# A change to a kernel

A Trainium2 kernel in raw Bass. Each change is traced through the code before it is run; then its result is given, and at the end why.

## The inputs

From the reference program:

~~~python
kernel_name = 'mk_adaln_d1_jaxref_r4_26d60f'
~~~

The reference program's inputs, by name, type and shape:

~~~text
L0_attn_X: float32 [2, 1024, 512]
L0_attn_W_in: float32 [512, 1536]
L0_attn_b_in: float32 [1536]
L0_attn_W_out: float32 [512, 512]
L0_attn_b_out: float32 [512]
L0_attn_gamma: float32 [512]
L0_attn_beta: float32 [512]
L0_ffn_gate_w: float32 [512, 8]
L0_ffn_w_gate: float32 [8, 512, 352]
L0_ffn_w_up: float32 [8, 512, 352]
L0_ffn_w_down: float32 [8, 352, 512]
L0_ffn_sw_gate: float32 [512, 704]
L0_ffn_sw_up: float32 [512, 704]
L0_ffn_sw_down: float32 [704, 512]
L0_c: float32 [2, 512]
L0_wmod: float32 [512, 3072]
~~~

## The kernel

This version passes the check below. Parts that the changes do not touch are left out, as marked.

~~~python
import numpy as np
import concourse.bass as bass
from concourse import mybir
from contextlib import ExitStack
F32, F32R, I32 = mybir.dt.float32, mybir.dt.float32r, mybir.dt.int32
ALU, ACT, AX = mybir.AluOpType, mybir.ActivationFunctionType, mybir.AxisListType
P = 128
B, S, D = 2, 1024, 512
T = B * S
NT = T // P
NB = NT // B
GT = 4
GN = GT * P
NG = T // GN
DC = D // P
# ... lines 16 to 37 left out
def build(nc, X, W_in, b_in, W_out, b_out, gamma, beta, gate_w, w_gate, w_up, w_down,
# ... lines 39 to 44 left out
    ctx = ExitStack()
    with ctx:
        ctx.enter_context(nc.allow_non_contiguous_dma(reason="vectors of a few hundred values"))
        def sem(name):
            return ctx.enter_context(nc.semaphore(name))
        def region(stack):
            return lambda name, shape, dt=F32: stack.enter_context(nc.sbuf_tensor(name, shape, dt))
        sb = region(ctx)
        with ExitStack() as r_phase:
            al = region(r_phase)
# ... lines 55 to 57 left out
        with ExitStack() as start:
            al = region(start)
# ... lines 60 to 62 left out
        with ExitStack() as r_phase:
            ew1 = region(r_phase)("ew1", [P, 2, EW], F32R)
        with ExitStack() as a_phase:
            al = region(a_phase)
            wqT = al("wqT", [P, DC, D])
            with ExitStack() as raw_phase:
                al2 = region(raw_phase)
# ... lines 70 to 73 left out
            junk = al("junk", [P, D])
# ... lines 75 to 87 left out
        pairs4 = sb("pairs4", [P, 1], F32R)
# ... lines 89 to 114 left out
        wc = sb("wc", [P, 2, 2, CT])
        begin = sb("begin", [P, 5])
        wt_hi = sb("wt_hi", [P, 2, NT, 1], F32R)
        with ExitStack() as r_phase:
            al = region(r_phase)
            gtR = al("gtR", [P, 2, NR, CAP], F32R)
            y = al("y", [P, CT, D])
            gsel = al("gsel", [P, CT, D])
            ht1 = al("ht1", [P, 2, DC, CAP], F32R)
        with ExitStack() as kv_phase:
            wkv = region(kv_phase)("wkv", [P, 2, 2, DC, D], F32R)
        with ExitStack() as y_phase:
            mw = region(y_phase)("mw", [P, B, 2, DC, D], F32R)
        sd = sb("sd", [P, 2, NS, D], F32R)
        xrow = sb("xrow", [P, 2, D])
        srow = sb("srow", [P, 2, D])
        with ExitStack() as a_phase:
            al = region(a_phase)
            xring = al("xring", [P, GT, D])
            with ExitStack() as kv_phase:
                al2 = region(kv_phase)
                ksb = al2("ksb", [P, 2, D])
                tq = al2("tq", [P, 2, D])
                with ExitStack() as first_phase:
                    al3 = region(first_phase)
                    brow = al3("brow", [1, 3 * D])
                    scw = al3("scw", [P, DC, B, Q4 // B])
# ... lines 142 to 147 stand in the diff
            bh = al("bh", [P, B, D], F32R)
            rows = al("rows", [P, GT, D])
            tmp = al("tmp", [P, DC, GN])
            with ExitStack() as m_phase:
                m32 = region(m_phase)("m32", [P, DC, D])
            stage = al("stage", [P, 2, 2 * D])
            with ExitStack() as one_hot_phase:
                al2 = region(one_hot_phase)
                hot_row = al2("hot_row", [P, HOTS, P], F32R)
                hot_col = al2("hot_col", [P, HOTS, 3, COLS], F32R)
                iota_c = al2("iota_c", [P, COLS])
                id1 = al2("id1", [P, NT])
            hx = al("hx", [P, GT, D])
        with ExitStack() as s_phase:
            al = region(s_phase)
            gtS = al("gtS", [P, 2, NS, GN], F32R)
            with ExitStack() as routing:
                al2 = region(routing)
                upper = al2("upper", [P, P])
                iota8 = al2("iota8", [P, NT, E])
                sc = al2("sc", [P, NT, E])
                eq = al2("eq", [P, NT, E])
                oh = al2("oh", [P, 2, NT, E])
                both = al2("both", [P, NT, E])
                within = al2("within", [P, NT, E])
                upto = al2("upto", [P, 3, NT, E])
                mx = al2("mx", [P, 2, NT, 1])
# ... lines 175 to 183 left out
        turned = lg[:, :, :].rearrange("p t e -> p (t e)")
        wt, rr, sl, wt_lo = [turned[:, 2 * NT * i:2 * NT * (i + 1)].rearrange("p (k t o) -> p k t o", k=2, o=1)
                             for i in range(4)]
        early = slots[:, 0:2, :].rearrange("p s (h n) -> p (s h) n", h=2)
        rawkv = [slots[:, 2 + i, :].rearrange("p (k n) -> p k n", k=DC) for i in range(2)]
        cos, sin = slots[:, 0, 0:S], slots[:, 0, S:2 * S]
        MOD_SLOT = (2, 3, 1, 0)
        bank = [ctx.enter_context(nc.psum_tensor(f"bank{i}", [P, GN], F32)) for i in range(8)]
        T_BANKS, K_BANKS, V_BANKS, W_BANK, MISC_BANK = (0, 1), (2, 4), (3, 5), 6, 7
        M_BANKS, H_BANKS = ((0, 1, 2, 3), (4, 5, 0, 1)), (7, 6)
        Y_BANKS, T2_BANKS, LG_BANK, PART_BANK = (2, 3), (6, 7), 1, 0
        GATE_BANKS, UP_BANKS, DOWN_BANKS, RT_BANKS = (2, 4), (3, 5), (6, 7), (0, 1)
        def s_down_bank(t):
            return bank[(6, 7, 0)[t % 3] if t < NT - GT else (6, 7)[t % 2]]
        consts, marks = sem("consts"), sem("marks")
        c_in, small_in, brow_in = sem("c_in"), sem("small_in"), sem("brow_in")
        early_in = [sem(f"early_in{k}") for k in range(DC)]
        kv_in = [sem(f"kv_in{i}") for i in range(2)]
        table_in, gw_in, wq_in, wo_in = sem("table_in"), sem("gw_in"), sem("wq_in"), sem("wo_in")
        bias_in, bout_in = sem("bias_in"), sem("bout_in")
        mod_in = [sem(f"mod_in{k}") for k in range(DC)]
        x_in = [sem(f"x_in{j}") for j in range(GT)]
        piece_in = [sem(f"piece_in{i}") for i in range(2)]
        mod_rows, mod_out = sem("mod_rows"), sem("mod_out")
        ga_in, sb_in, cb_in, gb_in = sem("ga_in"), sem("sb_in"), sem("cb_in"), sem("gb_in")
        dve_step, pool_step = sem("dve_step"), sem("pool_step")
        sc_ready, first_mm, first_row, spread_mm = sem("sc_ready"), sem("first_mm"), sem("first_row"), sem("spread_mm")
# ... lines 211 to 216 stand in the diff
        ve2_ready, rs2_ready, z_ready = sem("ve2_ready"), sem("rs2_ready"), sem("z_ready")
        t_mm, t_hi, t_lo = sem("t_mm"), sem("t_hi"), sem("t_lo")
        k_mm, v_mm, k_copied, k_sq, v_sq = sem("k_mm"), sem("v_mm"), sem("k_copied"), sem("k_sq"), sem("v_sq")
        multiplied, turned_kv, w_ready, w_mm = sem("multiplied"), sem("turned_kv"), sem("w_ready"), sem("w_mm")
        arow_ready, a_ready, wo_hi, wo_lo = sem("arow_ready"), sem("a_ready"), sem("wo_hi"), sem("wo_lo")
        swq_hi, swq_lo, mk_mm, m32_ready = sem("swq_hi"), sem("swq_lo"), sem("mk_mm"), sem("m32_ready")
        m_hi, m_lo, h_mm, h32_ready = sem("m_hi"), sem("m_lo"), sem("h_mm"), sem("h32_ready")
        bh_hi, bh_ready, st_ready = sem("bh_hi"), sem("bh_ready"), sem("st_ready")
        xh_ready, y_mm, x2_ready = sem("xh_ready"), sem("y_mm"), sem("x2_ready")
        ve3_ready, rs3_ready, h2_ready = sem("ve3_ready"), sem("rs3_ready"), sem("h2_ready")
        x2_out = [sem(f"x2_out{j}") for j in range(GT)]
        h2_out = [sem(f"h2_out{j}") for j in range(GT)]
        t2_mm, t2_hi, t2_lo, lg_mm = sem("t2_mm"), sem("t2_hi"), sem("t2_lo"), sem("lg_mm")
        parts_mm, parts_read = sem("parts_mm"), sem("parts_read")
        hi_done, lo_done = sem("hi_done"), sem("lo_done")
        hot_ready, hot_mm = sem("hot_ready"), sem("hot_mm")
        pad_in, tab_ready = sem("pad_in"), sem("tab_ready")
        lg_ready, exp_ready = sem("lg_ready"), sem("exp_ready")
        both_ready, rank_mm, rank_read = sem("both_ready"), sem("rank_mm"), sem("rank_read")
        slots_ready, loops_ready, cols_ready = sem("slots_ready"), sem("loops_ready"), sem("cols_ready")
        s_gu_mm, s_silu, s_mul, s_hi, s_lo = sem("s_gu_mm"), sem("s_silu"), sem("s_mul"), sem("s_hi"), sem("s_lo")
        s_down_mm, s_row = sem("s_down_mm"), sem("s_row")
        x2_in = [sem(f"x2_in{i}") for i in range(2)]
        s_out = [sem(f"s_out{i}") for i in range(2)]
        ew_in = [sem(f"ew_in{q}") for q in range(3)]
        ew_hi, ew_lo = sem("ew_hi"), sem("ew_lo")
        gi_ready, si_ready, picked_in = sem("gi_ready"), sem("si_ready"), sem("picked_in")
# ... lines 244 to 256 left out
        def tokens(t, part):
            j = t % GT
            return xt[:, t // GT, part, :, j * P:(j + 1) * P]
# ... lines 260 to 423 left out
        def _(pool):
# ... lines 425 to 443 left out
            def token_weight(t):
                pool.wait_ge(v_sq, t + 1)
# ... lines 446 to 503 left out
            def scatter(u, par):
                pool.tensor_copy(si[:, par, :], tab[:, bass.ds(u * CT, CT)]).then_inc(si_ready, 1)
                pool.wait_ge(si_ready, u + 1)
                for j in range(CT):
                    pool.wait_ge(y_ready, CT * u + j + 1 + 1)
                    pool.nop(nofuse=True)
                    pool.indirect_dma_start(out=out, out_offset=bass.IndirectOffsetOnAxis(ap=si[:, par, j:j + 1], axis=0),
                                            in_=y[:, j, :], in_offset=None, compute_op=ALU.add).then_inc(y_out, 16)
# ... lines 512 to 526 left out
                for par in range(2):
                    gather(2 * i + par + 2, par)
                    scatter(2 * i + par, par)
            for par in range(2):
                scatter(final + par, par)
        @block.scalar
        def _(act):
            def split_hi(n):
                arrived(act, n)
                for dst, src in split_views(n, 0):
                    last = nc.scalar.activation(dst, src, ACT.Copy)
                last.then_inc(hi_done, 1)
            def weights_hi(i):
                act.wait_ge(kv_in[i], 32)
                for k in range(DC):
                    nc.scalar.activation(wkv[:, 0, i, k, :], rawkv[i][:, k, :], ACT.Copy,
                                         scale=gb_col[:, 0, k:k + 1]).then_inc(w_hi, 1)
            def bias_row_hi(i):
                act.wait_ge(bias_mm, i + 1)
                nc.scalar.activation(bkv[:, i, :], bank[(W_BANK, MISC_BANK)[i]][:, :], ACT.Copy).then_inc(bias_hi, 1)
            def normed(t):
                act.wait_ge(rs2_ready, t + 1)
                if t >= 2:
                    act.wait_ge(t_mm, t - 1)
                nc.scalar.activation(hx[:, 2 + t % 2, :], hx[:, t % 2, :], ACT.Identity, bias=nm2[:, t:t + 1],
                                     scale=rs[:, 1, t:t + 1]).then_inc(z_ready, 1)
            def tokens_hi(t):
                act.wait_ge(t_mm, t + 1)
# ... lines 555 to 569 stand in the diff
                act.wait_ge(k_sq, t + 1)
                act.wait_ge(multiplied, t + 1)
                nc.scalar.activation(junk[:, :], bank[V_BANKS[t % 2]][:, :], ACT.Square,
                                     accum_out=nrm[:, t, 1:2]).then_inc(v_sq, 1)
            def read_misc(name):
                n = MISC.index(name)
                src = bank[W_BANK if name == "cos_a" else MISC_BANK][:, :]
                act.wait_ge(misc_mm, n + 1)
                if name == "s1":
                    last = nc.scalar.activation(bc_s[:, 1, :], src, ACT.Copy)
                elif name[0] == "q":
                    last = nc.scalar.activation(wqT[:, int(name[1]), :], src, ACT.Copy)
                else:
                    half = slice(0, GT) if name[-1] == "a" else slice(GT, NB)
                    src = src.rearrange("p (t f) -> p t f", t=GT)
                    if name[0] == "s":
                        last = nc.scalar.activation(cs[:, half, 0, :], src, ACT.Copy, scale=2.0)
                    else:
                        last = nc.scalar.activation(cs[:, half, 1, :], src, ACT.Identity, bias=ones[:, 0:1], scale=-2.0)
                last.then_inc(misc_read, 1)
            def a_rows(b):
                act.wait_ge(w_mm, NB * (b + 1))
                nc.scalar.activation(arow[:, b, :], bank[W_BANK][:, b * ROT:(b + 1) * ROT], ACT.Copy).then_inc(arow_ready, 1)
            def scaled_q(b, k):
                act.wait_ge(a_ready, b + 1)
                if b:
                    act.wait_ge(mk_mm, k + 1)
                elif k == 0:
                    act.wait_ge(misc_mm, MISC.index("qbias") + 1)
                    act.wait_ge(wo_lo, DC)
                nc.scalar.activation(swq[:, 0, k, :], wqT[:, k, :], ACT.Copy, scale=a_col[:, b, k:k + 1]).then_inc(swq_hi, 1)
            act.wait_ge(c_in, 16 * B)
            nc.scalar.activation(scT[:, :, :], cT[:, :, :], ACT.Silu)
            nc.scalar.activation(scw[:, :, :, :], cT[:, :, :].unsqueeze(3).to_broadcast([P, DC, B, Q4 // B]),
                                 ACT.Silu).then_inc(sc_ready, 1)
            act.wait_ge(first_mm, 1)
            nc.scalar.activation(mrow[:, 0, :], bank[MISC_BANK][:, :], ACT.Copy).then_inc(first_row, 1)
            act.wait_ge(spread_mm, 1)
            nc.scalar.activation(bc_s[:, 0, :], bank[K_BANKS[0]][:, :], ACT.Copy).then_inc(s0_ready, 1)
            act.wait_ge(small_in, 16 * 2)
            weights_hi(0)
            normed(0)
            tokens_hi(0)
            bias_row_hi(0)
            weights_hi(1)
            bias_row_hi(1)
            normed(1)
            act.wait_ge(sincos, 1)
            nc.scalar.activation(sin, sin, ACT.Square).then_inc(sinsq, 1)
            for t in range(NT):
                if t:
                    for name in SLOT_B.get(t - 1, ()):
                        if name not in BY_VECTOR:
                            read_misc(name)
# ... lines 624 to 630 stand in the diff
                for name in SLOT_A.get(t, ()):
                    read_misc(name)
                if t + 2 < NT:
                    normed(t + 2)
                if t in (7, 8):
                    act.wait_ge(wo_in, 32)
                    for k in (2 * (t - 7), 2 * (t - 7) + 1):
                        nc.scalar.activation(wo[:, 0, k, :], rawo[:, k, :], ACT.Copy).then_inc(wo_hi, 1)
                if NB + 2 <= t < NB + 2 + DC:
                    scaled_q(0, t - NB - 2)
            v_square(NT - 1)
            a_rows(1)
            for k in range(DC):
                scaled_q(1, k)
            def m_block_hi(b, i):
                act.wait_ge(m32_ready, DC * b + i + 1)
                nc.scalar.activation(mw[:, b, 0, i, :], m32[:, i, :], ACT.Copy).then_inc(m_hi, 1)
            def x_normed(t):
                n = NT + t
                act.wait_ge(x_in[n % GT], 16 * (n // GT + 1))
                nc.scalar.activation(xring[:, n % GT, :], xring[:, n % GT, :], ACT.Identity, bias=nm1[:, t:t + 1],
                                     scale=rs[:, 0, t:t + 1]).then_inc(xh_ready, 1)
            def tokens2_hi(t):
                g, j = t // GT, t % GT
                act.wait_ge(t2_mm, t + 1)
                if g and j == 0:
                    act.wait_ge(parts_mm, g)
                src = chunked(bank[T2_BANKS[t % 2]][:, :])
                nc.scalar.activation(tmp[:, :, j * P:(j + 1) * P], src, ACT.Copy)
                nc.scalar.activation(tokens(t, 0), src, ACT.Copy).then_inc(t2_hi, 1)
            def read_parts(g):
# ... lines 662 to 664 left out
                nc.scalar.activation(turned, bank[PART_BANK][:, 0:P], ACT.Copy).then_inc(parts_read, 1)
            for i in range(DC):
                m_block_hi(0, i)
            for b in range(B):
                act.wait_ge(h32_ready, b + 1)
                nc.scalar.activation(bh[:, b, :], u[:, b, :], ACT.Copy).then_inc(bh_hi, 1)
# ... lines 671 to 693 left out
            def s_hi_of(g, m):
# ... lines 695 to 702 left out
                nc.scalar.activation(gtS[0:r, 0, m, :], gbuf[n % 3][0:r, :], ACT.Copy).then_inc(s_hi, 1)
# ... lines 704 to 715 left out
            def expert_hi(w, par, q):
# ... lines 717 to 721 left out
                if q < 2:
                    nc.scalar.activation(ew[par][:, 0, lo:hi], ewst[:, slot, 0:hi - lo], ACT.Copy).then_inc(ew_hi, 1)
                    return
                full = H // P * D
                nc.scalar.activation(ew[par][:, 0, lo:lo + full], ewst[:, slot, 0:full], ACT.Copy)
                nc.scalar.activation(ew[par][0:RM[-1], 0, lo + full:hi], ewst[0:RM[-1], slot, full:NR * D], ACT.Copy)\
                    .then_inc(ew_hi, 1)
            def picked_hi(w, par, steps):
                for s in steps:
                    act.wait_ge(rt_mm, CT * w + s + 1)
                    src = bank[RT_BANKS[(par + s) % 2]]
                    if s < DC:
                        nc.scalar.activation(ht[par][:, 0, s, 0:GN], src[:, :], ACT.Copy).then_inc(rt_hi, 1)
                    else:
                        nc.scalar.activation(ht[par][:, 0, :, GN:CAP], src[:, :].rearrange("p (k t) -> p k t", k=DC),
                                             ACT.Copy).then_inc(rt_hi, 1)
            def select_gb(u, par, j):
# ... lines 739 to 741 left out
                nc.scalar.activation(gsel[:, j, :], bc_gb[:, 1, :], ACT.Copy, scale=wc[:, par, 1, j:j + 1])\
# ... lines 743 to 750 left out
            def r_hi_of(u, par, c):
# ... lines 752 to 756 left out
                nc.scalar.activation(gtR[0:r, 0, m, half * HALF:(half + 1) * HALF], gbuf[c % 3][0:r, 0:HALF],
                                     ACT.Copy)\
# ... lines 759 to 798 left out
        def _(dve):
# ... lines 800 to 804 left out
            def split_lo(n):
# ... lines 806 to 808 left out
                for (dst, src), (hi, _) in zip(split_views(n, 1), his):
                    last = dve.tensor_tensor(dst, src, hi.bitcast(F32), ALU.subtract)
# ... lines 811 to 817 left out
                statistics(xring[:, t % GT, :], mv1[:, t, :], ve[:, 0, t:t + 1], ve1_ready)
            def modulated(t):
                b, row = t // NB, hx[:, t % 2, :]
                dve.wait_ge(rs1_ready, t + 1)
                if t >= 2:
                    dve.wait_ge(z_ready, t - 1)
                if t == 0:
                    dve.wait_ge(s0_ready, 1)
                if t == NB:
                    dve.wait_ge(misc_read, MISC.index("c1") + 1)
                dve.scalar_tensor_tensor(row, xring[:, t % GT, :], mv1[:, t, 0:1], bc_c[:, b, :], ALU.subtract, ALU.mult)\
                    .then_inc(x_read, 1)
                dve.wait_ge(x_read, t + 1)
                link(dve.scalar_tensor_tensor(row, row, rs[:, 0, t:t + 1], bc_s[:, b, :], ALU.mult, ALU.add))
                link(dve.bn_stats(st6[:, :], row))
                link(dve.bn_aggr(mv2[:, t, :], st6[:, :]))
                dve.tensor_scalar_add(ve[:, 1, t:t + 1], mv2[:, t, 1:2], EPS)
                dve.tensor_scalar_mul(mv2[:, t, 0:1], mv2[:, t, 0:1], -1.0).then_inc(ve2_ready, 1)
            def tokens_lo(t):
                dve.wait_ge(t_hi, t + 1)
                dve.tensor_tensor(tokens(t, 1), chunked(bank[T_BANKS[t % 2]][:, :]), tokens(t, 0).bitcast(F32),
                                  ALU.subtract).then_inc(t_lo, 1)
            def weights_lo(i):
                for k in range(DC):
                    dve.wait_ge(w_hi, DC * i + k + 1)
                    dve.scalar_tensor_tensor(wkv[:, 1, i, k, :], rawkv[i][:, k, :], gb_col[:, 0, k:k + 1],
                                             wkv[:, 0, i, k, :].bitcast(F32), ALU.mult, ALU.subtract).then_inc(w_lo, 1)
            def bias_rows(i):
# ... lines 846 to 851 stand in the diff
                v = bank[V_BANKS[t % 2]]
                dve.wait_ge(k_copied, t + 1)
                dve.wait_ge(v_mm, t + 1)
                if t >= 2:
                    dve.wait_ge(w_mm, t - 1)
                dve.tensor_tensor(prod[:, t % 2, ROT:], v[:, :], ksb[:, t % 2, :], ALU.mult)
                dve.tensor_tensor(pairs(prod[:, t % 2, 0:ROT]), pairs(v[:, 0:ROT])[:, :, ::-1],
                                  pairs(ksb[:, t % 2, 0:ROT]), ALU.mult).then_inc(multiplied, 1)
                dve.wait_ge(multiplied, t + 1)
                if t < GT:
                    dve.wait_ge(misc_read, MISC.index("cos_a") + 1)
                elif t < NB:
                    dve.wait_ge(misc_read, MISC.index("cos_b") + 1)
                def rotary(a):
                    return a.rearrange("p (i f two) -> p i f two", i=2, two=2)
                table = cs[:, t % NB, :, :].unsqueeze(3).to_broadcast([P, 2, P, 2])
                dve.tensor_tensor(rotary(tq[:, t % 2, :]), rotary(prod[:, t % 2, 0:D]), table, ALU.mult)\
                    .then_inc(turned_kv, 1)
            def read_misc(name):
                src = bank[MISC_BANK]
                dve.wait_ge(misc_mm, MISC.index(name) + 1)
                if name == "c1":
                    dve.tensor_scalar_add(bc_c[:, 1, :], src[:, :], 1.0).then_inc(misc_read, 1)
                elif name == "qbias":
                    dve.wait_ge(bias_in, 32)
                    dve.tensor_tensor(q_col[:, 0, :], src[:, 0:DC], b_col[:, :], ALU.add).then_inc(misc_read, 1)
                elif name[0] == "a":
# ... lines 879 to 885 left out
                else:
# ... lines 887 to 892 left out
                    link(dve.scalar_tensor_tensor(gate, junk_rows, -1.0, gate, ALU.add, ALU.mult))
# ... lines 894 to 904 left out
            link(dve.tensor_reduce(rowsel[:, :], ident[:, :].rearrange("p (k r) -> p r k", k=4), AX.X, ALU.add))
            dve.tensor_tensor(pair1[:, :], ident[:, 0:1], ident[:, 1:2], ALU.add)
            dve.tensor_tensor(pairs4[:, :], rowsel[:, 0:1], rowsel[:, 1:2], ALU.add)
            link(dve.tensor_scalar_mul(nodd[:, :], rowsel[:, 1:2], -1.0))
            dve.tensor_copy(cntf[:, 0:1], nodd[:, :]).then_inc(marks, 1)
            x_statistics(0)
            x_statistics(1)
            dve.wait_ge(first_mm, 2)
            dve.tensor_copy(mrow[:, 1, :], bank[W_BANK][:, :]).then_inc(first_row, 1)
            dve.wait_ge(spread_mm, 2)
            link(dve.tensor_scalar_add(bc_c[:, 0, :], bank[V_BANKS[0]][:, :], 1.0))
            modulated(0)
            weights_lo(0)
            tokens_lo(0)
            bias_rows(0)
            modulated(1)
            weights_lo(1)
            bias_rows(1)
            x_statistics(2)
            dve.wait_ge(table_in, 32)
            dve.tensor_tensor(cos, cos, sin, ALU.mult).then_inc(sincos, 1)
            for t in range(NT):
                if t:
                    products(t - 1)
                    for name in SLOT_B.get(t - 1, ()):
                        if name in BY_VECTOR:
                            read_misc(name)
                if t + 2 < NT:
# ... lines 933 to 938 stand in the diff
                    wo_lo_part(2 * (t - 8))
                    wo_lo_part(2 * (t - 8) + 1)
                if NB + 2 <= t < NB + 2 + DC:
                    scaled_q_lo(0, t - NB - 2)
            products(NT - 1)
            read_misc("a1")
            for k in range(DC):
                scaled_q_lo(1, k)
            def m_block(b, i):
                dve.wait_ge(mk_mm, DC * (b + 1))
                dve.scalar_tensor_tensor(m32[:, i, :], bank[M_BANKS[b][i]][:, :], gb_col[:, 0, i:i + 1], bc_ga[:, b, :],
                                         ALU.mult, ALU.mult).then_inc(m32_ready, 1)
            def m_block_lo(b, i):
                dve.wait_ge(m_hi, DC * b + i + 1)
                dve.tensor_tensor(mw[:, b, 1, i, :], m32[:, i, :], mw[:, b, 0, i, :].bitcast(F32), ALU.subtract)\
                    .then_inc(m_lo, 1)
            def y_bias(b):
                row = u[:, b, :]
                dve.wait_ge(h_mm, b + 1)
                link(dve.tensor_tensor(row, bank[H_BANKS[b]][:, :], bout[:, :], ALU.add))
                link(dve.tensor_tensor(row, row, bc_s[:, b, :], ALU.add))
                dve.tensor_tensor(row, row, bc_ga[:, b, :], ALU.mult).then_inc(h32_ready, 1)
            def y_bias_rows(b):
                dve.wait_ge(bh_hi, b + 1)
                dve.scalar_tensor_tensor(bh[:, b, :], bh[:, b, :].bitcast(F32), nodd[:, :], u[:, b, :],
                                         ALU.mult, ALU.add).then_inc(bh_ready, 1)
            def residual_part(t):
                n, b = NT + t, t // NB
                dve.wait_ge(xh_ready, t + 1)
                dve.scalar_tensor_tensor(u[:, t % 2, :], bc_g[:, b, :], std1[:, t:t + 1], xring[:, n % GT, :],
                                         ALU.add, ALU.mult).then_inc(x_read, 1)
            def second_rows(t):
# ... lines 971 to 975 left out
                dve.scalar_tensor_tensor(rows[:, j, :], u[:, t % 2, :], mv1[:, t, 0:1], bank[Y_BANKS[t % 2]][:, :],
                                         ALU.add, ALU.add).then_inc(x2_ready, 1)
                dve.wait_ge(x2_ready, t + 1)
                statistics(rows[:, j, :], mv2[:, t, :], ve[:, 2, t:t + 1], ve3_ready)
            def ffn_rows(t):
# ... lines 981 to 987 left out
                dve.scalar_tensor_tensor(hx[:, j, :], hx[:, j, :], rs[:, 2, t:t + 1], bc_sb[:, b, :],
                                         ALU.mult, ALU.add).then_inc(h2_ready, 1)
            def tokens2_lo(t):
                dve.wait_ge(t2_hi, t + 1)
                dve.tensor_tensor(tokens(t, 1), chunked(bank[T2_BANKS[t % 2]][:, :]), tokens(t, 0).bitcast(F32),
# ... lines 993 to 1066 left out
            def shared_rows(g, tiles=range(GT)):
                b = g // (NG // B)
                for j in tiles:
# ... lines 1070 to 1073 left out
                    dve.tensor_tensor(xrow[:, t % 2, :], xrow[:, t % 2, :], srow[:, t % 2, :], ALU.add).then_inc(s_row, 1)
            full_e = [P, NT, E]
            def gate_scores():
# ... lines 1077 to 1079 left out
                dve.tensor_tensor(sc[:, :, :], lg[:, :, :], mx[:, 0, :, :].to_broadcast(full_e), ALU.subtract)\
                    .then_inc(lg_ready, 1)
            def highest_score():
                dve.wait_ge(exp_ready, 1)
                dve.wait_ge(tab_ready, 1)
                link(dve.tensor_reduce(mx[:, 0, :, 0], sc[:, :, :], AX.X, ALU.add))
                link(dve.reciprocal(mx[:, 1, :, 0], mx[:, 0, :, 0]))
                link(dve.tensor_tensor(sc[:, :, :], sc[:, :, :], mx[:, 1, :, :].to_broadcast(full_e), ALU.mult))
                top(0)
                link(dve.scalar_tensor_tensor(sc[:, :, :], oh[:, 0, :, :], -2.0, sc[:, :, :], ALU.mult, ALU.add))
            def second_score():
                top(1)
                dve.tensor_tensor(both[:, :, :], oh[:, 0, :, :], oh[:, 1, :, :], ALU.add).then_inc(both_ready, 1)
            def top(k):
                link(dve.tensor_reduce(wt[:, k, :, 0], sc[:, :, :], AX.X, ALU.max))
                link(dve.tensor_tensor(eq[:, :, :], sc[:, :, :], wt[:, k, :, :].to_broadcast(full_e), ALU.is_equal))
                link(dve.tensor_tensor(eq[:, :, :], eq[:, :, :], iota8[:, :, :], ALU.mult))
                link(dve.tensor_reduce(ix[:, k, :, 0], eq[:, :, :], AX.X, ALU.min))
                link(dve.tensor_tensor(oh[:, k, :, :], iota8[:, :, :], ix[:, k, :, :].to_broadcast(full_e), ALU.is_equal))
            def slots():
# ... lines 1100 to 1106 left out
                while step < NT:
                    dve.tensor_copy(upto[:, 3 - at, 0:step, :], upto[:, at, 0:step, :])
                    link(dve.tensor_tensor(upto[:, 3 - at, step:NT, :], upto[:, at, step:NT, :],
                                           upto[:, at, 0:NT - step, :], ALU.add))
# ... lines 1111 to 1113 left out
                for r in range(2, ROUNDS):
                    link(dve.scalar_tensor_tensor(cntf[:, 1:2], cntf[:, 0:1], float(CAP * r), cntf[:, 1:2], ALU.is_gt, ALU.add))
                link(dve.tensor_scalar(cntf[:, 1:2], cntf[:, 1:2], E / 2, E / 2, ALU.mult, ALU.add))
                dve.tensor_scalar_add(loops[:, 0:1], cntf[:, 1:2], -1.0)
                dve.tensor_scalar(loops[:, 1:2], cntf[:, 1:2], 2.0, -2.0, ALU.mult, ALU.add).then_inc(loops_ready, 1)
                link(dve.tensor_tensor(upto[:, 0, :, :], upto[:, at, :, :], upto[:, 0, :, :], ALU.subtract))
                link(dve.tensor_tensor(within[:, :, :], within[:, :, :], upto[:, 0, :, :], ALU.add))
                for k in range(2):
                    link(dve.tensor_tensor(upto[:, 1 + k, :, :], oh[:, k, :, :], within[:, :, :], ALU.mult))
                    link(dve.tensor_reduce(rr[:, k, :, 0], upto[:, 1 + k, :, :], AX.X, ALU.add))
# ... lines 1124 to 1126 left out
                for r in range(2, ROUNDS):
                    link(dve.scalar_tensor_tensor(flat(rd), flat(rr), float(CAP * r), flat(rd), ALU.is_ge, ALU.add))
                link(dve.scalar_tensor_tensor(flat(rr), flat(rd), -float(CAP), flat(rr), ALU.mult, ALU.add))
                link(dve.tensor_single_scalar(flat(qq), flat(rr), float(P), ALU.is_ge))
                for r in range(2, CT):
                    link(dve.scalar_tensor_tensor(flat(qq), flat(rr), float(P * r), flat(qq), ALU.is_ge, ALU.add))
                link(dve.scalar_tensor_tensor(flat(rr), flat(qq), -float(P), flat(rr), ALU.mult, ALU.add))
                link(dve.tensor_scalar(flat(sl), flat(ix), float(CT), float(E * CT), ALU.mult, ALU.add))
                link(dve.scalar_tensor_tensor(flat(sl), flat(rd), float(E * CT), flat(sl), ALU.mult, ALU.add))
                link(dve.tensor_tensor(flat(sl), flat(sl), flat(qq), ALU.add))
# ... lines 1137 to 1139 left out
            def columns():
# ... lines 1141 to 1145 left out
                link(dve.tensor_tensor(wf, wf, src[:, 2, :], ALU.add))
                link(dve.scalar_tensor_tensor(w01[:, 0, :], idf[:, :], 0.0, tab[:, :], ALU.is_equal, ALU.mult))
                link(dve.tensor_tensor(idf[:, :], idf[:, :], w01[:, 0, :], ALU.add))
# ... lines 1149 to 1154 left out
            def expert_lo(w, par, q):
# ... lines 1156 to 1162 left out
                for r, a, z, at in parts:
                    last = dve.tensor_tensor(ew[par][0:r, 1, a:z], ewst[0:r, slot, at:at + z - a],
# ... lines 1165 to 1176 left out
            def select_gb(u, par, j):
                dve.wait_ge(gs_ready, CT * u + j + 1)
                dve.scalar_tensor_tensor(gsel[:, j, :], bc_gb[:, 0, :], wc[:, par, 0, j:j + 1], gsel[:, j, :],
                                         ALU.mult, ALU.add).then_inc(gsel_ready, 1)
# ... lines 1181 to 1254 left out
        def _(pe):
            def product3(dst, a, b, first, last):
                nc.tensor.matmul(dst, a[0], b[0], start=first, stop=False)
                nc.tensor.matmul(dst, a[0], b[1], start=False, stop=False)
                return nc.tensor.matmul(dst, a[1], b[0], start=False, stop=last)
            def quarter(ap, k):
                return ap[k * Q4:(k + 1) * Q4, :]
            def first_rows():
                for k in range(DC):
                    pe.wait_ge(early_in[k], 16)
                    for i, to in enumerate((MISC_BANK, W_BANK)):
                        last = nc.tensor.matmul(quarter(bank[to], k), scw[:, k, :, :].rearrange("p b r -> p (b r)"),
                                                early[:, k, i * D:(i + 1) * D], start=True, stop=True)
                        if k == DC - 1:
                            last.then_inc(first_mm, 1)
            def spread_row(to, b, i):
                at = b * Q4 // B
                return nc.tensor.matmul(bank[to][:, :], rowsel[:, at:at + 1].to_broadcast([P, P]), mrow[:, i, :],
                                        start=True, stop=True)
            def bias_row(i):
                to = bank[(W_BANK, MISC_BANK)[i]]
                pe.wait_ge(kv_in[i], 32)
                for k in range(DC):
                    nc.tensor.matmul(quarter(to, k), gb_col[:, 1, k:k + 1].to_broadcast([P, Q4]), rawkv[i][:, k, :],
                                     start=True, stop=k > 0)
                pe.wait_ge(brow_in, 16)
                nc.tensor.matmul(quarter(to, 0), ones[0:1, 0:Q4], brow[:, (1 + i) * D:(2 + i) * D],
                                 start=False, stop=True).then_inc(bias_mm, 1)
            def transposes(t):
                pe.wait_ge(z_ready, t + 1)
                if t >= 2:
                    pe.wait_ge(t_lo, t - 1)
                for k in range(DC):
                    last = nc.tensor.transpose(bank[T_BANKS[t % 2]][:, k * P:(k + 1) * P],
                                               hx[:, 2 + t % 2, k * P:(k + 1) * P], ident[:, :])
                last.then_inc(t_mm, 1)
# ... lines 1291 to 1313 stand in the diff
                    last = spread_row((MISC_BANK), 1, 0 if name == "s1" else 1)
                elif name[0:3] in ("sin", "cos"):
                    src = cos if name[0] == "s" else sin
                    pe.wait_ge(sincos if name[0] == "s" else sinsq, 1)
                    for j in range(GT):
                        at = (j + (GT if name[-1] == "b" else 0)) * P
                        last = nc.tensor.transpose(to[:, j * P:(j + 1) * P], src[:, at:at + P], ident[:, :])
                elif name == "qbias":
                    for m in range(DC):
                        for k in range(DC):
                            last = nc.tensor.matmul(to[:, m:m + 1], q_columns(k, m), gb_col[:, 1, k:k + 1],
                                                    start=k == 0, stop=k == DC - 1)
                elif name[0] == "q":
                    pe.wait_ge(wq_in, 32)
                    for k in range(DC):
                        last = nc.tensor.transpose(to[:, k * P:(k + 1) * P], q_columns(k, int(name[1])), ident[:, :])
                elif name == "mod":
                    for k in range(DC):
                        pe.wait_ge(mod_in[k], 16)
                    for k in range(DC):
                        for v in range(4):
                            last = nc.tensor.matmul(to[Q4 * v:Q4 * v + B, :], scT[:, k, :],
                                                    slots[:, MOD_SLOT[k], v * D:(v + 1) * D],
                                                    start=k == 0, stop=k == DC - 1)
                else:
                    b = int(name[1])
                    pe.wait_ge(arow_ready, b + 1)
                    pe.wait_ge(consts, 5)
                    for two in range(2):
                        nc.tensor.matmul(to[:, 0:2], arow[:, b, two:ROT:2], asel[:, 2 * two:2 * two + 2],
                                         start=two == 0, stop=two == 1)
                    for half in range(2):
                        last = nc.tensor.matmul(to[:, 2 + half:3 + half], arow[:, b, half * P:(half + 1) * P],
# ... lines 1347 to 1350 left out
            def weighted_sums(t):
# ... lines 1352 to 1357 left out
                for k, part in enumerate(parts):
                    last = nc.tensor.matmul(quarter(bank[W_BANK], k)[:, b * ROT:(b + 1) * ROT],
                                            wtok[:, t:t + 1].to_broadcast([P, Q4]), part,
                                            start=t % NB == 0, stop=t % NB == NB - 1)
                last.then_inc(w_mm, 1)
            def m_matmul(b, chunks=range(DC)):
                for k in chunks:
                    pe.wait_ge(swq_lo, DC * b + k + 1)
                    for i in range(DC):
                        if b and k == 0 and i >= 2:
                            pe.wait_ge(m32_ready, i - 1)
                        last = product3(bank[M_BANKS[b][i]][:, :], [swq[:, s, k, i * P:(i + 1) * P] for s in range(2)],
                                        [wo[:, s, k, :] for s in range(2)], k == 0, k == DC - 1)
                    last.then_inc(mk_mm, 1)
            def h_matmul(b):
                pe.wait_ge(a_ready, b + 1)
                for k in range(DC):
                    last = product3(bank[H_BANKS[b]][:, :], [qah[:, b, s, k:k + 1].to_broadcast([P, P]) for s in range(2)],
                                    [wo[:, s, k, :] for s in range(2)], k == 0, k == DC - 1)
                last.then_inc(h_mm, 1)
            pe.wait_ge(consts, 4)
            pe.wait_ge(sc_ready, 1)
            first_rows()
            pe.wait_ge(first_row, 2)
            pe.wait_ge(marks, 1)
            for i in range(2):
                spread_row((K_BANKS, V_BANKS)[i][0], 0, i).then_inc(spread_mm, 1)
            pe.wait_ge(small_in, 32)
            bias_row(0)
            transposes(0)
# ... lines 1388 to 1393 stand in the diff
                    misc(name)
                kv_matmul(t, 1)
                for name in SLOT_B.get(t, ()):
# ... lines 1397 to 1403 stand in the diff
            weighted_sums(NT - 1)
            m_matmul(0, (1,))
            misc("a1")
            m_matmul(0, (2, 3))
            pe.wait_ge(misc_read, len(MISC))
            h_matmul(0)
            h_matmul(1)
            m_matmul(1)
            def shared_gate_up(g, chunks=range(NS)):
                for m in chunks:
                    n, r = NS * g + m, SM[m]
                    if m == 0:
                        pe.wait_ge(t2_lo, GT * (g + 1))
                        if g == 0:
                            pe.wait_ge(lo_done, UPS)
                            pe.wait_ge(x2_ready, NT)
                    if n >= 2:
                        pe.wait_ge(s_mul, n - 1)
                    if r == P // 2:
                        for k in range(DC):
                            last = product3(bank[GATE_BANKS[m % 2]][:, :], [sgu[:, s, k, m * P:UP_COL] for s in range(2)],
                                            [xt[:, g, s, k, :] for s in range(2)], k == 0, k == DC - 1)
                    else:
                        for i, to in enumerate((GATE_BANKS, UP_BANKS)):
                            for k in range(DC):
                                last = product3(bank[to[m % 2]][0:r, :],
                                                [sgu[:, s, k, i * UP_COL + m * P:i * UP_COL + m * P + r] for s in range(2)],
# ... lines 1431 to 1442 left out
            def shared_down(g, pairs=range(GT // 2)):
                for pair in pairs:
                    for chunks in (range(NS - 1), range(NS - 1, NS)):
                        for j in (2 * pair, 2 * pair + 1):
# ... lines 1447 to 1449 left out
                            for m in chunks:
# ... lines 1451 to 1453 left out
                                last = product3(s_down_bank(t)[:, :],
# ... lines 1455 to 1471 left out
            def expert_gate_up(u, par, ahead=True):
                for c in range(2 * NR):
# ... lines 1474 to 1479 left out
                    for i, to in enumerate((GATE_BANKS, UP_BANKS)):
                        for k in range(DC):
                            col = (i * DC + k) * H + m * P
                            last = product3(bank[to[c % 2]][0:r, 0:HALF], [ew[par][:, s, col:col + r] for s in range(2)],
# ... lines 1484 to 1487 left out
            def expert_down(u, par):
                pe.wait_ge(ew_lo, 3 * u + 3)
                for j in range(CT):
# ... lines 1491 to 1495 left out
                    for m in range(NR):
                        r, col = RM[m], 2 * DC * H + m * D
                        last = product3(bank[DOWN_BANKS[(par + j) % 2]][:, :],
# ... lines 1499 to 1501 left out
            def y_matmul(t):
                b, to = t // NB, bank[Y_BANKS[t % 2]][:, :]
# ... lines 1504 to 1507 left out
                for k in range(DC):
                    product3(to, [tokens(t, s)[:, k, :] for s in range(2)], [mw[:, b, s, k, :] for s in range(2)],
# ... lines 1510 to 1512 left out
                nc.tensor.matmul(to, pair1[:, :].to_broadcast([P, P]), bh[:, b, :], start=False, stop=True)\
# ... lines 1514 to 1555 left out
            for g in range(NG):
                if g:
                    shared_gate_up(g)
                if g == 1:
                    pe.wait_ge(both_ready, 1)
                    for i, lhs in enumerate((upper[:, :], ones[:, 0:1].to_broadcast([P, P]))):
# ... lines 1562 to 1605 left out
~~~

## The check

Each version is built for the chip and then run in the instruction-level simulator with its race detector on. The run must end, and the outputs must be finite and agree with the reference within bounds. A version can fail by a data race, a semaphore race, a deadlock, NaN or inf, wrong values, a read of memory that it has not written, or a refusal by the build. The simulator fills memory that was never written with NaN and refuses most reads of bytes that still belong to an earlier tile. The race detector takes semaphore waits and drains, with what follows from them, as order. Queue order serves between TensorE's matmuls and transposes, except in the row-tile case below; on another engine it does not order a compute instruction's write after an earlier compute instruction's read, whatever the distance. It also counts as data races, when nothing orders them, two engines on one PSUM bank and 32-partition quadrant, reads included; two matmuls from different row tiles of one tiling mode into one bank and quadrant; and two Pool instructions in which different Q7 cores both read or both write the same 16 partitions, the cores being counted from each operand's start partition. A wait on an engine's compute instruction covers its earlier compute instructions. Most reads of SBUF or PSUM bytes last written under another tensor's name are refused, padding included.

## Change 1, to the kernel above

~~~diff
--- before.py
+++ after.py
@@ -142,6 +142,8 @@
                 prod = al2("prod", [P, 2, 3 * ROT])
                 arow = al2("arow", [P, B, ROT])
                 cs = al2("cs", [P, NB, 2, P])
+                with ExitStack() as row_phase:
+                    kb = region(row_phase)("kb", [P, D])
                 bkv = al2("bkv", [P, 2, D], F32R)
                 mrow = al2("mrow", [P, 2, D])
             u = al("u", [P, 2, D])
@@ -211,6 +213,7 @@
         s0_ready = sem("s0_ready")
         w_hi, w_lo = sem("w_hi"), sem("w_lo")
         bias_mm, bias_hi, bias_ready = sem("bias_mm"), sem("bias_hi"), sem("bias_ready")
+        kb_mm, kb_ready = sem("kb_mm"), sem("kb_ready")
         sincos, sinsq = sem("sincos"), sem("sinsq")
         misc_mm, misc_read = sem("misc_mm"), sem("misc_read")
         ve1_ready, rs1_ready, x_read = sem("ve1_ready"), sem("rs1_ready"), sem("x_read")
@@ -555,15 +558,11 @@
                 if t == 2 * GT:
                     act.wait_ge(misc_mm, MISC.index("mod") + 1)
                 nc.scalar.activation(tokens(t, 0), chunked(bank[T_BANKS[t % 2]][:, :]), ACT.Copy).then_inc(t_hi, 1)
-            def k_row(t):
-                act.wait_ge(k_mm, t + 1)
-                if t >= 2:
-                    act.wait_ge(multiplied, t - 1)
-                nc.scalar.activation(ksb[:, t % 2, :], bank[K_BANKS[t % 2]][:, :], ACT.Copy).then_inc(k_copied, 1)
             def k_square(t):
                 if t:
                     act.wait_ge(v_sq, t)
-                nc.scalar.activation(junk[:, :], bank[K_BANKS[t % 2]][:, :], ACT.Square,
+                act.wait_ge(k_copied, t + 1)
+                nc.scalar.activation(junk[:, :], ksb[:, t % 2, :], ACT.Square,
                                      accum_out=nrm[:, t, 0:1]).then_inc(k_sq, 1)
             def v_square(t):
                 act.wait_ge(v_mm, t + 1)
@@ -624,7 +623,9 @@
                     v_square(t - 1)
                 if t == NB + 1:
                     a_rows(0)
-                k_row(t)
+                if t == 0:
+                    act.wait_ge(kb_mm, 1)
+                    nc.scalar.activation(kb[:, :], bank[W_BANK][:, :], ACT.Copy).then_inc(kb_ready, 1)
                 if t + 1 < NT:
                     tokens_hi(t + 1)
                 k_square(t)
@@ -846,6 +847,15 @@
                 dve.wait_ge(bias_hi, i + 1)
                 dve.scalar_tensor_tensor(bkv[:, i, :], bkv[:, i, :].bitcast(F32), nodd[:, :],
                                          bank[(W_BANK, MISC_BANK)[i]][:, :], ALU.mult, ALU.add).then_inc(bias_ready, 1)
+            def k_row(t):
+                dve.wait_ge(k_mm, t + 1)
+                if t == 0:
+                    dve.wait_ge(kb_ready, 1)
+                else:
+                    dve.wait_ge(multiplied, t)
+                if t >= 2:
+                    dve.wait_ge(k_sq, t - 1)
+                dve.tensor_tensor(ksb[:, t % 2, :], bank[K_BANKS[t % 2]][:, :], kb[:, :], ALU.add).then_inc(k_copied, 1)
             def products(t):
                 def pairs(a):
                     return a.rearrange("p (f two) -> p f two", two=2)
@@ -933,6 +943,7 @@
                     modulated(t + 2)
                 if t + 1 < NT:
                     tokens_lo(t + 1)
+                k_row(t)
                 if t + 3 < NT:
                     x_statistics(t + 3)
                 if t in (8, 9):
@@ -1291,23 +1302,27 @@
             def kv_matmul(t, i):
                 to = bank[(K_BANKS, V_BANKS)[i][t % 2]][:, :]
                 if t >= 2:
-                    pe.wait_ge((k_sq, v_sq)[i], t - 1)
+                    pe.wait_ge((k_copied, v_sq)[i], t - 1)
                 if i == 0:
                     pe.wait_ge(t_lo, t + 1)
                 for k in range(DC):
                     if t == 0:
                         pe.wait_ge(w_lo, DC * i + k + 1)
-                    product3(to, [tokens(t, s)[:, k, :] for s in range(2)], [wkv[:, s, i, k, :] for s in range(2)],
-                             k == 0, False)
+                    last = product3(to, [tokens(t, s)[:, k, :] for s in range(2)], [wkv[:, s, i, k, :] for s in range(2)],
+                                    k == 0, not i and k == DC - 1)
+                if i == 0:
+                    last.then_inc(k_mm, 1)
+                    return
                 if t == 0:
-                    pe.wait_ge(bias_ready, i + 1)
-                nc.tensor.matmul(to, pairs4[:, :].to_broadcast([P, P]), bkv[:, i, :], start=False, stop=True)\
-                    .then_inc((k_mm, v_mm)[i], 1)
+                    pe.wait_ge(bias_ready, 2)
+                nc.tensor.matmul(to, pairs4[:, :].to_broadcast([P, P]), bkv[:, 1, :], start=False, stop=True)\
+                    .then_inc(v_mm, 1)
             def misc(name):
                 n = MISC.index(name)
                 to = bank[W_BANK if name == "cos_a" else MISC_BANK]
                 if n < 2:
                     pe.wait_ge(bias_ready, 2)
+                    pe.wait_ge(kb_ready, 1)
                 else:
                     pe.wait_ge(misc_read, n)
                 if name in ("s1", "c1"):
@@ -1388,6 +1403,10 @@
             bias_row(1)
             for t in range(NT):
                 kv_matmul(t, 0)
+                if t == 0:
+                    pe.wait_ge(bias_ready, 1)
+                    nc.tensor.matmul(bank[W_BANK][:, :], pairs4[:, :].to_broadcast([P, P]), bkv[:, 0, :],
+                                     start=True, stop=True).then_inc(kb_mm, 1)
                 if t + 1 < NT:
                     transposes(t + 1)
                 for name in SLOT_A.get(t, ()):
@@ -1397,7 +1416,7 @@
                     misc(name)
                 if t:
                     weighted_sums(t - 1)
-            pe.wait_ge(k_sq, NT - 1)
+            pe.wait_ge(k_copied, NT)
             pe.wait_ge(v_sq, NT - 1)
             pe.wait_ge(t_lo, NT)
             m_matmul(0, (0,))
~~~

### Trace

1. The hunks in order.
 - `kb` [P, D] F32 (2048 B) is opened and closed inside `kv_phase`, just before `bkv`.
 - Semaphores `kb_mm` and `kb_ready` are added.
 - ACT's `k_row` goes. `k_square` now reads `ksb` after `k_copied`.
 - At t=0 ACT copies bank 6 to `kb`.
 - DVE gains `k_row(t)`: K bank + `kb` into `ksb`, called after `tokens_lo(t + 1)`.
 - `kv_matmul` drops the bias matmul for i=0, increments `k_mm` on the last product, and guards its bank with `k_copied`.
 - `misc` for n<2 also waits for `kb_ready`.
 - PE at t=0 issues a bias matmul into bank 6.
 - The exit wait becomes `k_copied >= NT`.

2. Space and aliasing. `row_phase` closes before `bkv` opens, so a stack allocator lays `kb` over `bkv[:, 0, :]` (2048 of 4096 B). Offsets from the base of `ksb`, with ROT = 256 because `prod[..., ROT:]` is D wide: ksb 0, tq 4096, prod 8192, arow 14336, cs 16384, kb/bkv 24576, mrow 28672, end 32768. There is no growth. `brow` and `scw` start at 8192 and end at 14848, so they do not reach `kb`.

3. Does the ACT write of `kb` destroy live `bkv[:, 0, :]`? Its readers are DVE `bias_rows(0)` and the new PE matmul. PE waits `bias_ready >= 1`, which DVE raises after `bias_rows(0)`. ACT waits `kb_mm >= 1`, raised when the matmul completes. The old bias matmul for i=0 is gone, and i=1 names `bkv[:, 1, :]`, beyond the first 2048 B. Both sides are ordered, and no later printed line reads the overwritten half as `bkv`.

4. Is `kb` intact until its last read, `k_row(15)`? `u`, `bh`, `rows` and `tmp` fill 0 to 24576. `m32` (8192 B) begins at 24576, exactly over `kb`. DVE writes it in `m_block(0, 0)` after `mk_mm >= 4`. DVE queue order would not cover this write after read. PE, however, issues `m_matmul(0, ...)` after `pe.wait_ge(k_copied, NT)`, so `mk_mm` carries the completion of `k_row(15)`. `stage` shares the bytes of `m32`; its writers are left out.

5. Value in bank 6. `bkv` is first hi = Copy(bank), then `hi * nodd + bank`. Rows p%32==0 hold the rounded bias and rows p%32==1 hold bank - hi. `pairs4` is one at both, so the matmul sums hi and lo over four quarters into every output row. `start=True, stop=True` overwrites. `k_row` adds that once, so `ksb` equals the former K row up to fp32 rounding. The square of K now reads `ksb`, bias included. For K, `not i and k == DC - 1` closes the group at k=3; for V the last product is not stopped and the bias matmul closes it.

6. Bank 6 hazards. Before the matmul, ACT read it in `bias_row_hi(0)` and DVE in `bias_rows(0)`, which waited on `bias_hi`; `bias_ready >= 1` covers both. After it, ACT reads and raises `kb_ready`. The next PE writers are `cos_a` and `weighted_sums`. Could `cos_a` start during the read? The first `misc` has n=0 and waits `kb_ready >= 1`, and later PE instructions follow that wait in the queue.

7. K banks 2 and 4. `kv_matmul(0, 0)` writes bank 2, earlier read by ACT for `bc_s`. Its `t_lo >= 1` follows `t_hi`, a later ACT instruction. For t=2 PE waits `k_copied >= 1`, hence `k_row(0)` is complete; for t=15, `k_copied >= 14` gives `k_row(13)`. DVE is now the only reader, so no ACT and DVE pair meets there. The V banks keep `v_sq`, which follows `multiplied`.

8. `ksb` slots. `k_row(2)` rewrites slot 0: `multiplied >= 2` covers `products(1)` and so `products(0)`, and `k_sq >= 1` covers ACT's `k_square(0)`. For t=15 the waits are 15 and 14, covering both readers of tile 13. At t=1 slot 1 is fresh. Reads after writes are covered by `k_copied >= t+1` in `k_square` and `products`. `u` later overlays `ksb`: `y_bias` waits `h_mm`, and PE issued `h_matmul` after `a1`, which needed `arow_ready >= 2`, set by ACT after `k_square(15)`.

9. The `junk` buffer: `k_square(t)` still waits `v_sq >= t`, and `v_square(t)` still waits `k_sq >= t+1`. The Pool token weight waits on `v_sq`, which covers `k_sq`. Both sums stay ordered.

10. Deadlock at t=0. PE runs `kv_matmul(0, 0)` on `t_lo` 1 and `w_lo` 1 to 4, then waits `bias_ready` 1, all raised before the DVE loop. ACT passes `sincos`, which DVE raises before its loop, then `kb_mm`. PE's `transposes(1)` needs `z_ready` 2, already issued by `normed(1)`. ACT `tokens_hi(1)` precedes `k_square(0)`, DVE `tokens_lo(1)` gets `t_hi` 2, then `k_row(0)` finds `k_mm` 1 and `kb_ready` 1. ACT's `k_square(0)` then proceeds.

11. Middle trip, t=7: does anything ahead of `k_row(7)` need ACT work behind `k_square(7)`? `products(6)` needs `v_mm` 7, `w_mm` 5 and `cos_b`. ACT's own `v_square(6)`, ahead of `k_square(7)`, already required `multiplied` 7. `modulated(9)` needs `z_ready` 8, from ACT's trip 5. `tokens_lo(8)` needs `tokens_hi(8)`, ahead of `k_square(7)`. A vector read from SLOT_B(6) depends only on misc reads that ACT makes ahead of `k_square(7)`. For a second misc in SLOT_A(7), PE waits on an ACT read after `k_square(7)`, but `k_mm` 8 and `transposes(8)` were issued earlier. At t=9, `a_rows(0)` stands before `k_square(9)`. No cycle appears; the slot tables are left out.

12. Last trip and exit: `k_row(15)` makes `k_copied` 16 = NT. `M_BANKS[0]` = (0, 1, 2, 3) then has `t_lo` 16, `k_copied` 16 and `v_sq` 15 (bank 3 last held tile 14). Bank 4 for `m_matmul(1)` is covered by `k_copied` too. The removed `k_sq >= NT - 1` is implied by `v_sq >= NT - 1`.

13. Legality: DVE `tensor_tensor` takes one PSUM and one SBUF input, both fp32. The Trainium skill's PSUM page limits VectorE to one PSUM tensor input, which this meets. The new matmul has two F32R operands and one full bank of 512 fp32. The printed semaphores stay below the 256 on the core, of which some are reserved.

14. Weighing: no fault found. The riskiest new access is the `kb` copy over `bkv[:, 0, :]`, closed by `act.wait_ge(kb_mm, 1)`; its later overwrite by `m32` is closed by `pe.wait_ge(k_copied, NT)`. What remains uncertain is the hidden slot tables and Pool code. The forecast is a pass.

Verdict before the run: it passes the check (chance of passing: 88 in 100).

### Result

The version passed the check. It also gave the right result on a Trainium2 chip.

## Why change 1 passed

A near version read memory that it had not written, or went out of bounds:

~~~text
RuntimeError: Attempt to read data for sbuf tensor u (id: 79) accessed memory that's potentially conflicting with
  - ksb (line 51, 
~~~

From that version to this one:

~~~diff
--- before.py
+++ after.py
@@ -143,4 +143,6 @@
                 arow = al2("arow", [P, B, ROT])
                 cs = al2("cs", [P, NB, 2, P])
+                with ExitStack() as row_phase:
+                    kb = region(row_phase)("kb", [P, D])
                 bkv = al2("bkv", [P, 2, D], F32R)
                 mrow = al2("mrow", [P, 2, D])
@@ -624,5 +626,5 @@
                 if t == 0:
                     act.wait_ge(kb_mm, 1)
-                    nc.scalar.activation(u[:, 0, :], bank[W_BANK][:, :], ACT.Copy).then_inc(kb_ready, 1)
+                    nc.scalar.activation(kb[:, :], bank[W_BANK][:, :], ACT.Copy).then_inc(kb_ready, 1)
                 if t + 1 < NT:
                     tokens_hi(t + 1)
@@ -854,5 +856,5 @@
                 if t >= 2:
                     dve.wait_ge(k_sq, t - 1)
-                dve.tensor_tensor(ksb[:, t % 2, :], bank[K_BANKS[t % 2]][:, :], u[:, 0, :], ALU.add).then_inc(k_copied, 1)
+                dve.tensor_tensor(ksb[:, t % 2, :], bank[K_BANKS[t % 2]][:, :], kb[:, :], ALU.add).then_inc(k_copied, 1)
             def products(t):
                 def pairs(a):
~~~

The easiest place to break was the home of the broadcast K bias, which `k_row` reads on all sixteen tiles, up to `k_row(15)`. It must lie on bytes that nothing rewrites before that last read.

The near version kept it in `u[:, 0, :]`. `u` opens after `kv_phase` closes, so it starts at the base of `ksb`, and `u[:, 0, :]` covers the same 2048 B as `ksb[:, 0, :]`. `k_row(0)` writes that slot, so by `k_row(1)` those bytes were last written as `ksb`. The message names exactly this pair, a read of `u` against `ksb`. The likely refused instruction is the addition in `k_row`, since the message gives no instruction.

Here `kb = region(row_phase)("kb", [P, D])` places the row 24576 B past that base, over `bkv[:, 0, :]` only. That half is dead by then: PE's matmul into bank 6 was its last reader, and ACT waits `kb_mm` before writing `kb`. The V bias uses `bkv[:, 1, :]`, beyond the overlap. The later overwrite by `m32` needs `mk_mm`, which follows `pe.wait_ge(k_copied, NT)`.

The deciding rule is the check's: most reads of SBUF or PSUM bytes last written under another tensor's name are refused. It is stated with the check and matches the message.

The trace in hindsight. The forecast was right. Steps 2, 3 and 4 decided it: the offsets put `kb` at 24576 over `bkv[:, 0, :]`, the `kb_mm` wait follows the last reader of that half, and `m32` at the same offset comes only after `k_copied` reaches 16. Step 8 also noted that `u` overlays `ksb`, the overlap behind the near version's refusal. Steps 4, 11 and 14 touched left-out lines: the writers of `stage`, the slot tables and the Pool code. The pass settles in the simulator the doubt about the slot tables and Pool code. The chip run gave the right result, though it proves no ordering by itself.

To carry over. When a value read throughout a loop is parked in a buffer that shares addresses with another phase's tensors, compute the byte offsets and check that no overlapping tensor is written on those bytes between the buffer's write and its last read, and that the bytes it covers have no reader left.
